# A change to a kernel

A Trainium2 kernel in Tile for eight cores. Each change is traced through the code before it is run; then its result is given, and at the end why.

## The reference

~~~python
import numpy as np
import jax
import jax.numpy as jnp
def _softmax(x, axis=-1):
    return jax.nn.softmax(x, axis=axis)
def _gelu(x):
    return jax.nn.gelu(x, approximate=True)
def _silu(x):
    return jax.nn.silu(x)
def _sigmoid(x):
    return jax.nn.sigmoid(x)
def _layernorm(x, axis=-1, eps=1e-05):
    m = jnp.mean(x, axis=axis, keepdims=True)
    v = jnp.var(x, axis=axis, keepdims=True)
    return (x - m) / jnp.sqrt(v + eps)
def _scatter_add(tgt, idx, src, axis=0):
    return tgt.at[idx].add(src)
def _segment_sum(src, seg, n):
    return jax.ops.segment_sum(src, seg, n)
kernel_name = 'mk_sandwich_d1_jaxref_r8_0c12e7'
def setup_float32(seed: int=0):
    np.random.seed(seed)
    _w = jnp.asarray
    def _L0_attn_setup():
        import jax, jax.numpy as jnp
        import numpy as np
        B, S, D, H = (2, 256, 128, 16)
        HD = D // H
        LN_EPS = 1e-05
        key = jax.random.key(0)
        ks = jax.random.split(key, 8)
        inv = 1.0 / np.sqrt(D)
        return {'embedded': jax.random.normal(ks[0], (B, S, D), dtype=jnp.float32), 'Wq': jax.random.normal(ks[1], (D, D), dtype=jnp.float32) * inv, 'bq': jax.random.normal(ks[2], (D,), dtype=jnp.float32) * 0.01, 'Wk': jax.random.normal(ks[3], (D, D), dtype=jnp.float32) * inv, 'bk': jax.random.normal(ks[4], (D,), dtype=jnp.float32) * 0.01, 'Wv': jax.random.normal(ks[5], (D, D), dtype=jnp.float32) * inv, 'bv': jax.random.normal(ks[6], (D,), dtype=jnp.float32) * 0.01, 'gamma': jnp.ones((D,), dtype=jnp.float32), 'beta': jnp.zeros((D,), dtype=jnp.float32)}
    _L0_attn_in = _L0_attn_setup()
    def _L0_ffn_setup():
        import jax, jax.numpy as jnp
        import numpy as np
        EPS = 1e-08
        def _ternary_linear(x, w):
            alpha = jnp.mean(jnp.abs(w))
            w_t = jnp.sign(w) * (jnp.abs(w) > 0.5 * alpha).astype(w.dtype)
            w_q = w + jax.lax.stop_gradient(w_t - w)
            d = x.shape[-1]
            rms = jnp.sqrt(jnp.sum(x * x, axis=-1, keepdims=True)) / jnp.sqrt(jnp.asarray(d, x.dtype))
            x_norm = x / (rms + EPS)
            return jnp.einsum('bsd,fd->bsf', x_norm, w_q)
        key = jax.random.key(0)
        k1, k2, k3 = jax.random.split(key, 3)
        d_model, d_ff = (128, 512)
        B, S = (4, 512)
        x = jax.random.normal(k1, (B, S, d_model), dtype=jnp.float32)
        w_up = jax.random.normal(k2, (d_ff, d_model), dtype=jnp.float32) * 0.02
        w_down = jax.random.normal(k3, (d_model, d_ff), dtype=jnp.float32) * 0.02
        return {'x': x, 'w_up': w_up, 'w_down': w_down}
    _L0_ffn_in = _L0_ffn_setup()
    _d = {'L0_attn_embedded': _L0_attn_in['embedded'], 'L0_attn_Wq': _L0_attn_in['Wq'], 'L0_attn_bq': _L0_attn_in['bq'], 'L0_attn_Wk': _L0_attn_in['Wk'], 'L0_attn_bk': _L0_attn_in['bk'], 'L0_attn_Wv': _L0_attn_in['Wv'], 'L0_attn_bv': _L0_attn_in['bv'], 'L0_attn_gamma': _L0_attn_in['gamma'], 'L0_attn_beta': _L0_attn_in['beta'], 'L0_ffn_w_up': _L0_ffn_in['w_up'], 'L0_ffn_w_down': _L0_ffn_in['w_down']}
    _x0 = _d['L0_attn_embedded']
    _d['L0_attn_embedded'] = jax.random.normal(jax.random.fold_in(jax.random.key(0), 1), (16, 512, 128), dtype=_x0.dtype)
    del _x0
    return _d
def reference_float32(L0_attn_embedded, L0_attn_Wq, L0_attn_bq, L0_attn_Wk, L0_attn_bk, L0_attn_Wv, L0_attn_bv, L0_attn_gamma, L0_attn_beta, L0_ffn_w_up, L0_ffn_w_down):
    def _L0_attn_ref(embedded, Wq, bq, Wk, bk, Wv, bv, gamma, beta):
        import jax, jax.numpy as jnp
        import numpy as np
        B, S, D, H = (2, 256, 128, 16)
        HD = D // H
        LN_EPS = 1e-05
        b, s, d = embedded.shape
        q = embedded @ Wq.T + bq
        k = embedded @ Wk.T + bk
        v = embedded @ Wv.T + bv
        q = q.reshape(b, s, H, HD).transpose(0, 2, 1, 3)
        k = k.reshape(b, s, H, HD).transpose(0, 2, 1, 3)
        v = v.reshape(b, s, H, HD).transpose(0, 2, 1, 3)
        qk = jnp.einsum('bhqd,bhkd->bhqk', q, k)
        qk = jnp.where(jnp.isnan(qk), -jnp.inf, qk)
        qk = qk / jnp.float32(np.sqrt(s))
        p = jax.nn.softmax(qk, axis=-1)
        p = jnp.where(jnp.isnan(p), 0.0, p)
        v = jnp.where(jnp.isnan(v), 0.0, v)
        mask = jnp.triu(jnp.ones((s, s), dtype=p.dtype), k=0)
        p = p * mask
        z = jnp.einsum('bhqk,bhkd->bhqd', p, v)
        z = z.reshape(b, s, d)
        x = embedded + z
        mu = jnp.mean(x, axis=-1, keepdims=True)
        var = jnp.mean(jnp.square(x - mu), axis=-1, keepdims=True)
        out = (x - mu) * jax.lax.rsqrt(var + LN_EPS) * gamma + beta
        return out
    def _L0_ffn_ref(x, w_up, w_down):
        import jax, jax.numpy as jnp
        import numpy as np
        EPS = 1e-08
        def _ternary_linear(x, w):
            alpha = jnp.mean(jnp.abs(w))
            w_t = jnp.sign(w) * (jnp.abs(w) > 0.5 * alpha).astype(w.dtype)
            w_q = w + jax.lax.stop_gradient(w_t - w)
            d = x.shape[-1]
            rms = jnp.sqrt(jnp.sum(x * x, axis=-1, keepdims=True)) / jnp.sqrt(jnp.asarray(d, x.dtype))
            x_norm = x / (rms + EPS)
            return jnp.einsum('bsd,fd->bsf', x_norm, w_q)
        h = jax.nn.gelu(_ternary_linear(x, w_up), approximate=False)
        return _ternary_linear(h, w_down)
    x = L0_attn_embedded
    x = x + _layernorm(_L0_attn_ref(_layernorm(x, axis=-1), L0_attn_Wq, L0_attn_bq, L0_attn_Wk, L0_attn_bk, L0_attn_Wv, L0_attn_bv, L0_attn_gamma, L0_attn_beta), axis=-1)
    x = x + _layernorm(_L0_ffn_ref(_layernorm(x, axis=-1), L0_ffn_w_up, L0_ffn_w_down), axis=-1)
    return x
_drawn_inputs = setup_float32
def setup_float32(seed=0):
    import zlib
    import numpy as np
    out = dict(_drawn_inputs(seed))
    spreads = {'L0_attn_gamma': (1.0, 0.2), 'L0_attn_beta': (0.0, 0.1)}
    factors = {'L0_attn_Wq': 8.0,
     'L0_attn_bq': 33.687,
     'L0_attn_Wk': 8.0,
     'L0_attn_bk': 64.0,
     'L0_attn_Wv': 3.872,
     'L0_attn_bv': 36.002}
    for name, (base, spread) in spreads.items():
        noise = np.random.default_rng([zlib.crc32(name.encode()), seed]).standard_normal(out[name].shape)
        drawn = base * np.exp(spread * noise) if base else spread * noise
        out[name] = jnp.asarray(drawn.astype(out[name].dtype))
    for name, factor in factors.items():
        out[name] = (out[name] * factor).astype(out[name].dtype)
    return out
def setup_inputs():
    return {k: jnp.asarray(v).astype(jnp.bfloat16) for k, v in setup_float32(0).items()}
def reference(**inputs):
    out = reference_float32(**{k: v.astype(jnp.float32) for k, v in inputs.items()})
    return jax.tree.map(lambda v: v.astype(jnp.bfloat16), out)
~~~

## The kernel

This version passes the check below.

~~~python
import numpy as np
from concourse import mybir
import concourse.bass as bass
F32 = mybir.dt.float32
BF = mybir.dt.bfloat16
AF = mybir.ActivationFunctionType
OP = mybir.AluOpType
AX = mybir.AxisListType
ET = mybir.EngineType
NB = 2
S = 512
SCALE = float(1.0 / np.sqrt(512.0))
SHIFT_C = 0.45
SHIFT_0 = 28.0 * float(np.sqrt(512.0))
LN_EPS = 1e-5
RMS_EPS = 1e-8
DEN_LO, DEN_HI = 1e-30, 1e35
NEG = -1e30
BIG = 3e38
SQ_EPS = float(np.sqrt(LN_EPS))
def input_shard_spec():
    return {"L0_attn_embedded": (("core_a", "core_b", "hbm"), None, None)}
def kernel(tc, ins, outs):
    nc = tc.nc
    from contextlib import ExitStack
    with ExitStack() as st:
        sb = st.enter_context(tc.sbuf_pool(name="sb", bufs=1))
        wk = st.enter_context(tc.sbuf_pool(name="wk", bufs=4))
        pp = st.enter_context(tc.sbuf_pool(name="pp", bufs=8))
        ps_s = st.enter_context(tc.psum_pool(name="ps_s", bufs=3))
        ps_z = st.enter_context(tc.psum_pool(name="ps_z", bufs=1))
        ps_m = st.enter_context(tc.psum_pool(name="ps_m", bufs=1))
        _body(tc, nc, ins, outs, sb, wk, pp, ps_s, ps_z, ps_m)
def _body(tc, nc, ins, outs, sb, wk, pp, ps_s, ps_z, ps_m):
    V, A, P, T = nc.vector, nc.scalar, nc.gpsimd, nc.tensor
    U16 = mybir.dt.uint16
    ins = {k_: v_[tuple(slice(None) for _ in v_.shape)] for k_, v_ in ins.items()}
    x = ins["L0_attn_embedded"]
    out = outs[0][:, :, :]
    x_sb = sb.tile([128, 4, 2, 128], BF, name="x_sb")
    wn = {nm: sb.tile([128, 128], BF, name=nm) for nm in ("Wk", "Wq", "Wv")}
    rows = sb.tile([1, 3, 128], BF, name="rows")
    gb = sb.tile([128, 2, 128], BF, name="gb")
    wup = sb.tile([128, 4, 128], BF, name="wup")
    wdn = sb.tile([128, 512], BF, name="wdn")
    for g, q_ in ((0, nc.sync), (1, nc.scalar)):
        q_.dma_start(out=x_sb[:, g].rearrange("p e f -> p (e f)"),
                     in_=x[0, 256 * g:256 * g + 256, :].rearrange("(p e) f -> p (e f)", e=2))
    nc.sync.dma_start(out=wn["Wk"][:], in_=ins["L0_attn_Wk"])
    nc.scalar.dma_start(out=wn["Wq"][:], in_=ins["L0_attn_Wq"])
    for i, nm in enumerate(("bq", "bk", "bv")):
        nc.sync.dma_start(out=rows[:, i, :], in_=ins["L0_attn_" + nm][None, :])
    nc.sync.dma_start(out=wn["Wv"][:], in_=ins["L0_attn_Wv"])
    nc.sync.dma_start(out=x_sb[:, 2:4].rearrange("p g e f -> p g (e f)"),
                      in_=x[1].rearrange("(g p e) f -> p g (e f)", p=128, e=2))
    for i, nm in enumerate(("gamma", "beta")):
        nc.sync.dma_start(out=gb[:, i, :], in_=ins["L0_attn_" + nm].partition_broadcast(128))
    nc.sync.dma_start(out=wup[:], in_=ins["L0_ffn_w_up"].rearrange("(c p) d -> p c d", p=128))
    nc.sync.dma_start(out=wdn[:], in_=ins["L0_ffn_w_down"])
    ident = sb.tile([128, 128], BF, name="ident")
    ones_f = sb.tile([128, 128], F32, name="ones_f")
    ones_b = sb.tile([128, 128], BF, name="ones_b")
    hmask = sb.tile([128, 16], F32, name="hmask")
    blk = sb.tile([128, 16, 8], F32, name="blk")
    den_w = sb.tile([128, 48], BF, name="den_w")
    c_mh = sb.tile([128, 8], F32, name="c_mh")
    c_ph = sb.tile([128, 8], F32, name="c_ph")
    mk01 = sb.tile([128, 2, 64], BF, name="mk01")
    c_ve = sb.tile([128, 2, 2], F32, name="c_ve")
    c_eps = sb.tile([128, 8], F32, name="c_eps")
    padr = sb.tile([1, 2, 4, 32], BF, name="padr")
    padq = sb.tile([1, 2, 2, 160], BF, name="padq")
    wqT = sb.tile([128, 128], BF, name="wqT")
    wvT = sb.tile([128, 128], BF, name="wvT")
    wqP = sb.tile([128, 2, 2, 160], BF, name="wqP")
    wkP = sb.tile([128, 2, 4, 32], BF, name="wkP")
    selK = sb.tile([128, 2, 2, 160], BF, name="selK")
    bcol = sb.tile([128, 10], F32, name="bcol")
    wupT = sb.tile([128, 512], BF, name="wupT")
    wdT = sb.tile([128, 4, 128], BF, name="wdT")
    xl = sb.tile([128, 4, 2, 128], BF, name="xl")
    x1p = sb.tile([128, 4, 2, 128], F32, name="x1p")
    cst = sb.tile([128, 4, 2], F32, name="cst")
    xnT = sb.tile([128, 4, 2, 128], BF, name="xnT")
    fin = [sb.tile([128, 260 if u == 3 else 256], BF, name=f"fin{u}") for u in range(4)]
    fl = sb.tile([128, 4, 2, 17], BF, name="fl")
    hT = [sb.tile([128, 4, 2, 128], BF, name=f"hT{u}") for u in range(4)]
    xlT = [sb.tile([128, 512], BF, name=f"xlT{b}") for b in range(NB)]
    qT = [sb.tile([128, 4, 512], BF, name=f"qT{b}") for b in range(NB)]
    kT = [sb.tile([128, 2, 512], BF, name=f"kT{b}") for b in range(NB)]
    qab = [sb.tile([128, 512], BF, name=f"qab{b}") for b in range(NB)]
    V1 = [sb.tile([128, 64, 48], BF, name=f"V1_{b}") for b in range(NB)]
    V0 = [sb.tile([128, 64, 48], BF, name=f"V0_{b}") for b in range(NB)]
    ev = [sb.tile([128, 8, 256 if i < 3 else 128 if i == 3 else 130], BF, name=f"ev{i}") for i in range(5)]
    esl = (slice(16, 48), slice(0, 32))
    def qsl(t_, t):
        g, hb = t // 2, t % 2
        return t_[:, g, hb, 16 - 16 * hb:144 - 16 * hb]
    def m_tile(shape, dt):
        return ps_m.tile(shape, dt, name="m", tag="m")
    def s_tile(shape, dt):
        return ps_s.tile(shape, dt, name="S", tag="S")
    free = {"V": 0.0, "P": 0.0}
    def pick(v, p):
        return ("V", v) if free["V"] + v <= free["P"] + p + 100 else ("P", p)
    def eng(c):
        return V if c[0] == "V" else P
    def bn(dst, srcs):
        n = len(srcs)
        bss = [wk.tile([128, 6], F32, name=f"bs{i}") for i in range(n)]
        for i in range(n):
            yield "V", 202, ((1,) if i == 0 else ())
            V.bn_stats(bss[i][:], srcs[i])
        for i in range(n):
            yield "V", 75, (n,)
            V.bn_aggr(dst[i], bss[i][:])
    def prep_stats(b, pre):
        mv = wk.tile([128, 4, 2], F32, name="mv")
        rs = wk.tile([128, 4], F32, name="rs")
        for i in (0, 2):
            yield from bn([mv[:, i, :], mv[:, i + 1, :]], [x_sb[:, 2 * b + i // 2, e, :] for e in range(2)])
            yield "P", 144, (1,)
            P.tensor_tensor(rs[:, i:i + 2], mv[:, i:i + 2, 1], c_eps[:, 0:2], op=OP.add)
            yield "P", 664, (1,)
            P.tensor_tensor(rs[:, i:i + 2], rs[:, i:i + 2], c_mh[:, 0:2], op=OP.pow)
        for i in range(4):
            yield "V", 223, ((7,) if i == 0 else (9,) if i == 1 else (3,) if i == 2 else ())
            V.tensor_scalar(xl[:, 2 * b + i // 2, i % 2, :], x_sb[:, 2 * b + i // 2, i % 2, :],
                            mv[:, i, 0:1], rs[:, i:i + 1], op0=OP.subtract, op1=OP.mult)
        yield "M", 600, (1,), 430
        xo = xlT[b][:].rearrange("f (g p e) -> f g e p", g=2, e=2)
        if pre:
            tp = [s_tile([128, 2, 128], BF) for _ in range(2)]
            for i in range(4):
                T.transpose(tp[i // 2][:, i % 2, :], xl[:, 2 * b + i // 2, i % 2, :], ident[:])
            V.tensor_copy(xo[:, 0], tp[0][:])
            A.copy(xo[:, 1], tp[1][:])
        else:
            tp = m_tile([128, 2, 2, 128], BF)
            for i in range(4):
                T.transpose(tp[:, i // 2, i % 2, :], xl[:, 2 * b + i // 2, i % 2, :], ident[:])
            V.tensor_copy(xo, tp[:])
    def xq(b, e0, e1):
        return xlT[b][:].rearrange("f (c e r) -> f e c r", e=2, r=16)[:, e0:e1]
    def do_qab(b, e0, e1, mk, act):
        n = 256 * (e1 - e0)
        q0 = mk([128, n], F32)
        T.matmul(q0[:], wqT[:], xq(b, e0, e1), start=True, stop=True)
        o = qab[b][:, 256 * e0:256 * e1]
        if act:
            A.activation(o, q0[:], AF.Abs, bias=bcol[:, 6:7], scale=1.0)
        else:
            V.tensor_scalar(o, q0[:], bcol[:, 6:7], None, op0=OP.add)
            V.tensor_scalar(o.bitcast(U16), o.bitcast(U16), 0x7FFF, None, op0=OP.bitwise_and)
    def do_k(b, g, mk, act):
        k0 = mk([128, 512], F32)
        T.matmul(k0[:], wkP[:, g], xlT[b][:], start=True, stop=True)
        if act:
            A.activation(kT[b][:, g, :], k0[:], AF.Identity, bias=bcol[:, 4 + g:5 + g], scale=1.0)
        else:
            V.tensor_scalar(kT[b][:, g, :], k0[:], bcol[:, 4 + g:5 + g], None, op0=OP.add)
    def do_q(b, t, e0, e1, mk, act):
        n = 256 * (e1 - e0)
        q1 = mk([128, n], F32)
        T.matmul(q1[:], qsl(wqP, t), xq(b, e0, e1), start=True, stop=False)
        T.matmul(q1[:], qsl(selK, t), qab[b][:, 256 * e0:256 * e1], start=False, stop=True)
        o = qT[b][:, t, 256 * e0:256 * e1]
        if act:
            A.activation(o, q1[:], AF.Identity, bias=bcol[:, t:t + 1], scale=1.0)
        else:
            V.tensor_scalar(o, q1[:], bcol[:, t:t + 1], None, op0=OP.add)
    def do_v(b, mk):
        v0 = mk([128, 4, 128], F32)
        T.matmul(v0[:], ones_b[0:1, :], rows[:, 2:3, :].broadcast_to([1, 4, 128]), start=True, stop=False, skip_group_check=True)
        for j in range(4):
            T.matmul(v0[:, j, :], xlT[b][:, 128 * j:128 * j + 128], wvT[:], start=False, stop=True, skip_group_check=True)
        V.tensor_copy(V1[b][:, :, 16:24], v0[:].rearrange("p j (h d) -> p (j h) d", d=8))
    def do_v0(b):
        V.tensor_copy(V0[b][:, :, 16:24], V1[b][:, :, 16:24])
    def rest0():
        yield "M", 950, (), 1000
        wp2 = m_tile([128, 128], BF)
        T.transpose(wp2[:], wn["Wv"][:], ident[:])
        V.tensor_copy(wvT[:], wp2[:])
        do_v(0, m_tile)
        yield "V", 202, (1,)
        do_v0(0)
        yield "M", 660, (), 300
        do_qab(0, 1, 2, m_tile, False)
        for t in range(2):
            yield "M", 392, (t + 1,), 430
            do_q(0, t, 1, 2, m_tile, False)
        yield "M", 658, (), 430
        do_k(0, 1, m_tile, False)
        for t in range(2, 4):
            yield "M", 658, (), 860
            do_q(0, t, 0, 2, m_tile, False)
    def proj1a():
        yield "M", 990, (1,), 430
        do_qab(1, 0, 2, m_tile, False)
        yield "M", 598, (), 860
        do_v(1, m_tile)
        yield "V", 202, (1,)
        do_v0(1)
        yield "M", 658, (), 430
        do_k(1, 0, m_tile, False)
        for t in range(2):
            yield "M", 658, (), 860
            do_q(1, t, 0, 2, m_tile, False)
    def proj1b():
        yield "M", 658, (), 430
        do_k(1, 1, m_tile, False)
        for t in range(2, 4):
            yield "M", 658, (), 860
            do_q(1, t, 0, 2, m_tile, False)
    def prep_ffn_w():
        ws = ((wup[:].rearrange("p c d -> p (c d)"), "u"), (wdn[:], "d"))
        asum = wk.tile([128, 2], F32, name="asum")
        for i, (w2, nm) in enumerate(ws):
            yield "V", 602, ()
            V.tensor_reduce(asum[:, i:i + 1], w2, axis=AX.X, op=OP.add, apply_absolute_value=True)
        yield "M", 140, (1,), 100
        tp = m_tile([128, 2], F32)
        T.matmul(tp[:], ones_f[:], asum[:], start=True, stop=True)
        thr = wk.tile([128, 2, 2], F32, name="thr")
        V.tensor_scalar(thr[:, 0, :], tp[:], 0.5 / 65536.0, None, op0=OP.mult)
        V.tensor_scalar(thr[:, 1, :], tp[:], -0.5 / 65536.0, None, op0=OP.mult)
        for i, (w2, nm) in enumerate(ws):
            lt = wk.tile([128, 512], BF, name="lt")
            wt = wk.tile([128, 512], BF, name="wt")
            yield "V", 263, (1,)
            V.tensor_scalar(lt[:], w2, thr[:, 1, i:i + 1], None, op0=OP.is_lt)
            yield "V", 663, (1,)
            V.scalar_tensor_tensor(wt[:], w2, thr[:, 0, i:i + 1], lt[:], op0=OP.is_gt, op1=OP.subtract)
            yield "M", 331, (1,), 430
            pt = m_tile([128, 4, 128], BF)
            for c in range(4):
                T.transpose(pt[:, c, :], wt[:, 128 * c:128 * c + 128], ident[:])
            if nm == "u":
                V.tensor_copy(wupT[:].rearrange("d (c f) -> d c f", c=4), pt[:])
            else:
                V.tensor_copy(wdT[:], pt[:])
    POW = {1: 505, 2: 664, 4: 983}
    def chain(u, es, zt):
        e0, e1 = es[0], es[-1] + 1
        E = e1 - e0
        R = range(E)
        den = zt[:].rearrange("p r (e s) -> p e r s", e=2)[:, e0:e1, :, 8]
        zv = zt[:].rearrange("p r (e s) -> p e r s", e=2)[:, e0:e1]
        rec = wk.tile([128, E, 16], F32, name="rec")
        a = wk.tile([128, E, 128], F32, name="a")
        yield "V", 69 + 100 * E, ()
        V.reciprocal(rec[:], den)
        c = pick(69 + 133 * E, 40 + 290 * E)
        yield *c, (1,)
        eng(c).tensor_tensor(a[:].rearrange("p e (r d) -> p e r d", d=8), zv[:, :, :, 0:8],
                             rec[:].rearrange("p e (r o) -> p e r o", o=1).broadcast_to([128, E, 16, 8]), op=OP.mult)
        c = pick(69 + 133 * E, 40 + 290 * E)
        yield *c, (1,)
        eng(c).tensor_tensor(a[:], a[:], xl[:, u, e0:e1, :], op=OP.add)
        mv = wk.tile([128, 3, E, 2], F32, name="cmv")
        ve = wk.tile([128, 4, E], F32, name="cve")
        rs = wk.tile([128, 4, E], F32, name="crs")
        o = wk.tile([128, E, 128], F32, name="o")
        yield from bn([mv[:, 0, e, :] for e in R], [a[:, e, :] for e in R])
        yield "P", 143, (1,)
        P.tensor_tensor(ve[:, 0, :], mv[:, 0, :, 1], c_eps[:, 0:E], op=OP.add)
        yield "P", POW[E], (1,)
        P.tensor_tensor(rs[:, 0, :], ve[:, 0, :], c_mh[:, 0:E], op=OP.pow)
        for e in R:
            yield "V", 263, (E + 2,)
            V.scalar_tensor_tensor(o[:, e, :], a[:, e, :], mv[:, 0, e, 0:1], gb[:, 0, :], op0=OP.subtract, op1=OP.mult)
        for e in R:
            yield "V", 263, (E, E + 1 + e)
            V.scalar_tensor_tensor(o[:, e, :], o[:, e, :], rs[:, 0, e:e + 1], gb[:, 1, :], op0=OP.mult, op1=OP.add)
        yield from bn([mv[:, 1, e, :] for e in R], [o[:, e, :] for e in R])
        yield "P", 143, (1,)
        P.tensor_tensor(ve[:, 1, :], mv[:, 1, :, 1], c_eps[:, 0:E], op=OP.add)
        yield "P", POW[E], (1,)
        P.tensor_tensor(rs[:, 1, :], ve[:, 1, :], c_mh[:, 0:E], op=OP.pow)
        for e in R:
            yield "V", 263, (1 + e,)
            V.scalar_tensor_tensor(x1p[:, u, e0 + e, :], o[:, e, :], rs[:, 1, e:e + 1], x_sb[:, u, e0 + e, :], op0=OP.mult, op1=OP.add)
        yield from bn([mv[:, 2, e, :] for e in R], [x1p[:, u, e0 + e, :] for e in R])
        yield "P", 146, (1,)
        P.tensor_tensor(ve[:, 2:4, :], mv[:, 2:3, :, 1].broadcast_to([128, 2, E]), c_ve[:, :, 0:E], op=OP.add)
        yield "P", POW[2 * E], (1,)
        P.tensor_tensor(rs[:, 2:4, :], ve[:, 2:4, :], c_ph[:, 0:2 * E].rearrange("p (a e) -> p a e", a=2), op=OP.pow)
        yield "V", 70, ()
        V.tensor_tensor(cst[:, u, e0:e1], mv[:, 1, :, 0], rs[:, 1, :], op=OP.mult)
        lim = wk.tile([128, E, 16], F32, name="lim")
        yield "P", 150, ()
        P.tensor_scalar(lim[:], den, DEN_LO, DEN_HI, op0=OP.max, op1=OP.min)
        yield "P", 150, (1,)
        P.tensor_tensor(fl[:, u, e0:e1, 0:16], lim[:], den, op=OP.subtract)
        yield "P", 110, (3,)
        P.tensor_tensor(fl[:, u, e0:e1, 16], cst[:, u, e0:e1], cst[:, u, e0:e1], op=OP.subtract)
        rr = wk.tile([128, E], F32, name="rr")
        yield "V", 70, (5,)
        V.scalar_tensor_tensor(rr[:], rs[:, 3, :], RMS_EPS, rs[:, 2, :], op0=OP.mult, op1=OP.add)
        yield "V", 80, (1,)
        V.reciprocal(rr[:], rr[:])
        xn = wk.tile([128, E, 128], BF, name="xn")
        for e in R:
            yield "V", 256, (1 + e,)
            V.tensor_scalar(xn[:, e, :], x1p[:, u, e0 + e, :], mv[:, 2, e, 0:1], rr[:, e:e + 1], op0=OP.subtract, op1=OP.mult)
        yield "M", 65 + 67 * E, (1,), 107 * E
        tp = m_tile([128, E, 128], BF)
        for e in R:
            T.transpose(tp[:, e, :], xn[:, e, :], ident[:])
        V.tensor_copy(xnT[:, u, e0:e1, :], tp[:])
    def flags():
        fr = wk.tile([128, 1], F32, name="fr")
        yield "V", 130, ()
        V.tensor_scalar(fl[:], fl[:], 0.0, None, op0=OP.not_equal)
        yield "V", 200, (1,)
        V.tensor_reduce(fr[:], fl[:].rearrange("p u e s -> p (u e s)"), axis=AX.X, op=OP.max)
        yield "M", 65, (1,), 60
        tp = m_tile([128, 1], F32)
        T.matmul(tp[:], ones_f[:], fr[:], start=True, stop=True)
        V.tensor_copy(fin[3][:, 256:258], tp[:].broadcast_to([128, 2]))
    def ffn_up(u, es):
        e0, e1 = es[0], es[-1] + 1
        hp = s_tile([128, 4, e1 - e0, 128], F32)
        for c in range(4):
            T.matmul(hp[:, c], wupT[:, 128 * c:128 * c + 128], xnT[:, u, e0:e1, :], start=True, stop=True)
        return hp
    def gelu(u, es, hp):
        A.activation(hT[u][:, :, es[0]:es[-1] + 1, :], hp[:], AF.Gelu)
    def ffn(u, es, tail, send):
        e0, e1 = es[0], es[-1] + 1
        E = e1 - e0
        R = range(E)
        yield "G", 0, (1,)
        gelu(u, es, ffn_up(u, es))
        h = hT[u]
        hs = wk.tile([128, 4, E, 128], BF, name="hs")
        if tail:
            A.activation(hs[:], h[:, :, e0:e1, :], AF.Square)
            yield "S", 0, (1,), 520 * E
            y = s_tile([128, E, 129], F32)
        else:
            for e in R:
                c = pick(335, 1110)
                yield *c, (1 + e,)
                eng(c).tensor_tensor(hs[:, :, e], h[:, :, e0 + e], h[:, :, e0 + e], op=OP.mult)
            yield "H", 0, (E + 1,), 860
            y = m_tile([128, E, 129], F32)
        for e in R:
            for c in range(4):
                T.matmul(y[:, e, 0:128], h[:, c, e0 + e, :], wdT[:, c, :], start=(c == 0), stop=(c == 3))
        mv = wk.tile([128, E, 2], F32, name="ymv")
        yield "S" if tail else "H", 0, ((1,) if tail else (1, 2)), 220 * E
        for e in R:
            for c in range(4):
                T.matmul(y[:, e, 128:129], hs[:, c, e, :], ones_b[:, 0:1], start=(c == 0), stop=(c == 3))
        ms = wk.tile([128, E], F32, name="ms")
        rm = wk.tile([128, E], F32, name="rm")
        ry = wk.tile([128, E], F32, name="ry")
        yield "V", 67, (1,)
        V.tensor_scalar(ms[:], y[:, :, 128], 1.0 / 512.0, None, op0=OP.mult)
        yield "P", POW[E], (1,)
        P.tensor_tensor(rm[:], ms[:], c_ph[:, 0:E], op=OP.pow)
        yield "P", 152, (1,)
        P.tensor_scalar(rm[:], rm[:], RMS_EPS, SQ_EPS, op0=OP.add, op1=OP.mult)
        yield "P", 146, (1,)
        P.tensor_tensor(rm[:], rm[:], rm[:], op=OP.mult)
        bss = [wk.tile([128, 6], F32, name=f"bs{e}") for e in R]
        for e in R:
            yield "V", 198, ()
            V.bn_stats(bss[e][:], y[:, e, 0:128])
        for e in R:
            yield "V", 75, (E,)
            V.bn_aggr(mv[:, e, :], bss[e][:])
        yield "P", 144, (1,)
        P.tensor_tensor(rm[:], rm[:], mv[:, :, 1], op=OP.add)
        yield "P", POW[E], (1,)
        P.tensor_tensor(ry[:], rm[:], c_mh[:, 0:E], op=OP.pow)
        last = (u, e0) == (3, 1)
        yo = wk.tile([128, E, 128], F32, name="yo")
        cc = wk.tile([128, E], F32, name="cc")
        yield "V", 70, (1,)
        V.tensor_tensor(cc[:], mv[:, :, 0], ry[:], op=OP.mult)
        if last:
            yield "V", 263, ()
            V.scalar_tensor_tensor(yo[:, 0, :], y[:, 0, 0:128], ry[:, 0:1], x1p[:, u, e0, :], op0=OP.mult, op1=OP.add)
            yield "V", 70, ()
            V.tensor_tensor(cc[:], cc[:], cst[:, u, e0:e1], op=OP.add)
            yield "V", 196, (1,)
            V.tensor_scalar(fin[u][:, 128:256], yo[:, 0, :], cc[:, 0:1], None, op0=OP.subtract)
        else:
            yield "V", 70, (1,)
            V.tensor_tensor(cc[:], cc[:], cst[:, u, e0:e1], op=OP.add)
            for e in R:
                yield "F" if (e == E - 1 and not tail) else "V", 319, (1 + e,)
                V.tensor_scalar(yo[:, e, :], y[:, e, 0:128], ry[:, e:e + 1], cc[:, e:e + 1], op0=OP.mult, op1=OP.subtract)
            c = pick(69 + 133 * E, 90 + 295 * E)
            yield *c, (1,)
            eng(c).tensor_tensor(fin[u][:, 128 * e0:128 * e1].rearrange("p (e f) -> p e f", f=128), yo[:], x1p[:, u, e0:e1, :], op=OP.add)
        send(u, es)
    pairs = [(b, g, e, j) for b in range(NB) for g in range(2) for e in range(2) for j in range(4)]
    s_of, p_of, pm_of, z_of = {}, {}, {}, {}
    def scores(m):
        b, g, e, j = pairs[m]
        s = [s_tile([128, 2, 2, 256], F32) for _ in range(2)]
        s_of[m] = s
        if m > 5:
            T.matmul(s[0][:, 0].rearrange("p a q -> p (a q)"), ident[:], xlT[0][:], start=True, stop=True)
        for hb in range(2):
            for hh in range(4):
                T.matmul(s[hh // 2][:, hh % 2, hb, :], kT[b][32 * hh:32 * hh + 32, g, 128 * j:128 * j + 128],
                         qT[b][32 * hh:32 * hh + 32, 2 * g + hb, 256 * e:256 * e + 256], start=True, stop=True)
    def expo(m, pr):
        b, g, e, j = pairs[m]
        p = pp.tile([128, 2, 2, 256], BF, name="P")
        p_of[m, pr] = p
        A.activation(p[:], s_of[m][pr][:], AF.Exp, bias=0.0, scale=SCALE)
    def mask(m, pr, on):
        b, g, e, j = pairs[m]
        p = p_of[m, pr]
        pm = pp.tile([128, 4, 64], BF, name="Pm")
        pm_of[m, pr] = pm
        if on == "V":
            V.tensor_tensor(pm[:], p[:].rearrange("p a h q -> p (a h) q")[:, :, 64 * j:64 * j + 64],
                            mk01[:, e:e + 1, :].broadcast_to([128, 4, 64]), op=OP.mult)
            return
        P.affine_select(pm[:].rearrange("p u (c r) -> p u c r", r=16),
                        p[:].rearrange("p a h q -> p (a h) q")[:, :, 64 * j:64 * j + 64].rearrange("p u (c r) -> p u c r", r=16),
                        pattern=[[0, 4], [-32, 4], [-1, 16]], compare_op=OP.is_ge, fill=0.0,
                        base=-16 * e, channel_multiplier=1)
    def pv(m):
        b, g, e, j = pairs[m]
        u = 2 * b + g
        if u not in z_of:
            z_of[u] = ps_z.tile([128, 2, 256], F32, name="Z", tag="Z")
        z = z_of[u]
        for hh in range(4):
            T.matmul(z[32 * hh:32 * hh + 32, :, 64 * j:256], den_w[:, esl[e]], p_of[m, hh // 2][:, hh % 2, :, 64 * j:256],
                     start=(j == 0 and e == 0), stop=False, skip_group_check=True)
        for hb in range(2):
            if j:
                for hh in range(4):
                    T.matmul(z[32 * hh:32 * hh + 32, hb, 0:64 * j], V1[b][:, 16 * j + 8 * g + 2 * hh + hb, esl[e]],
                             p_of[m, hh // 2][:, hh % 2, hb, 0:64 * j], start=False, stop=False, skip_group_check=True)
        for hb in range(2):
            for hh in range(4):
                T.matmul(z[32 * hh:32 * hh + 32, hb, 64 * j:64 * j + 64], V0[b][:, 16 * j + 8 * g + 2 * hh + hb, esl[e]],
                         pm_of[m, hh // 2][:, 2 * (hh % 2) + hb, :], start=False, stop=(j == 3), skip_group_check=True)
    def z_transpose(u):
        zt = wk.tile([128, 16, 32], F32, name="zt")
        V.transpose(zt[:], z_of[u][:].rearrange("p h (c r) -> p r h c", r=16))
        return zt
    ov = out.rearrange("(r b) (g p e) f -> b g p r (e f)", b=2, p=128, e=2)
    ov3 = out.rearrange("(r b) (g p e) f -> b g e p r f", b=2, p=128, e=2)
    with tc.collective(replica_groups=[list(range(8))], shared_outs=[e_[:] for e_ in ev], sems=5) as coll, \
            tc.manual_schedule(engines={ET.PE, ET.Activation, ET.DVE, ET.Pool}):
        def send(u, es):
            i = u + es[0]
            if i == 4:
                if not jobs["c3", E0].done:
                    finish(jobs["c3", E0])
                finish(jobs["fl"])
            src = fin[u][:, 128 * es[0]:258 if i == 4 else 128 * es[-1] + 128]
            coll.remote_dma_broadcast_einops(ev[i][:], src, remote_sem=coll.sems[i], repeat="R p f -> S p R f")
            coll.wait_inc(coll.sems[i], 16, acquire=[ev[i][:]])
            nc.sync.dma_start(out=ov[u // 2, u % 2] if len(es) == 2 else ov3[u // 2, u % 2, es[0]],
                              in_=ev[i][:, :, 0:128] if i == 4 else ev[i][:])
        A.preload_act_table(AF.Exp)
        P.memset(ones_b[:], 1.0)
        P.affine_select(ident[:], ones_b[:], pattern=[[-1, 128]], compare_op=OP.is_equal, fill=0.0, base=0, channel_multiplier=1)
        V.memset(ones_f[:], 1.0)
        P.affine_select(hmask[:], ones_f[:, 0:16], pattern=[[-8, 16]], compare_op=OP.is_ge, fill=0.0, base=0, channel_multiplier=1)
        P.affine_select(hmask[:], hmask[:], pattern=[[8, 16]], compare_op=OP.is_ge, fill=0.0, base=7, channel_multiplier=-1)
        P.memset(c_mh[:], -0.5)
        P.memset(c_ph[:], 0.5)
        P.memset(c_eps[:], LN_EPS)
        P.memset(c_ve[:, 0, :], 0.0)
        P.memset(c_ve[:, 1, :], LN_EPS)
        P.memset(V0[0][:].rearrange("p a c -> p (a c)").bitcast(F32), 0.0)
        P.memset(den_w[:], 0.0)
        P.memset(den_w[:, 24:25], 1.0)
        V.memset(V1[0][:].rearrange("p a c -> p (a c)").bitcast(F32), 0.0)
        V.memset(V1[0][:, :, 24:25], 1.0)
        V.memset(padr[:].rearrange("p q a b -> p (q a b)"), 0.0)
        V.memset(padq[:].rearrange("p q a b -> p (q a b)"), 0.0)
        V.memset(wkP[:].rearrange("p a b c -> p (a b c)"), 0.0)
        V.memset(wqP[:].rearrange("p a b c -> p (a b c)"), 0.0)
        V.memset(selK[:].rearrange("p a b c -> p (a b c)"), 0.0)
        V.tensor_copy(blk[:], hmask[:].rearrange("p (h o) -> p h o", o=1).broadcast_to([128, 16, 8]))
        for e in range(2):
            P.affine_select(mk01[:, e, :].rearrange("p (c r) -> p c r", r=16), ones_b[:, 0:64].rearrange("p (c r) -> p c r", r=16),
                            pattern=[[-32, 4], [-1, 16]], compare_op=OP.is_ge, fill=0.0, base=-16 * e, channel_multiplier=1)
        def v_zero(b, W_):
            yield "P", 1308, ()
            W_.memset(V1[b][:].rearrange("p a c -> p (a c)").bitcast(F32), 0.0)
            yield "P", 283, ()
            W_.memset(V1[b][:, :, 24:25], 1.0)
            yield "P", 1308, ()
            W_.memset(V0[b][:].rearrange("p a c -> p (a c)").bitcast(F32), 0.0)
        P.memset(padq[:, :, :, 16:144].rearrange("p g hb (hh s) -> p (g hb) hh s", s=32)[:, :, :, 8], -SHIFT_0)
        P.memset(padr[:, :, :, 8:9], 1.0)
        P.memset(padr[:, :, :, 24:25], 1.0)
        wp = s_tile([128, 3, 128], BF)
        for i, nm in enumerate(("Wk", "Wq")):
            T.transpose(wp[:, i, :], wn[nm][:], ident[:])
        sq = wk.tile([128, 128], F32, name="sq")
        ss = wk.tile([128, 1], F32, name="ss")
        A.activation(sq[:], wn["Wk"][:], AF.Square, accum_out=ss[:])
        A.copy(wqT[:], wp[:, 1, :])
        for g in range(2):
            A.copy(wkP[:, g].rearrange("p hh (hb s) -> p hh hb s", hb=2)[:, :, :, 0:8],
                   wp[:, 0, 64 * g:64 * g + 64].rearrange("p (hh hb d) -> p hh hb d", hb=2, d=8))
        for g in range(2):
            A.copy(wqP[:, g, :, 16:144].rearrange("p hb (hh s) -> p hb hh s", s=32)[:, :, :, 0:8],
                   wp[:, 1, 64 * g:64 * g + 64].rearrange("p (hh hb d) -> p hb hh d", hb=2, d=8))
        bp = m_tile([128, 10], F32)
        T.matmul(bp[:, 9:10], blk[:].rearrange("p h d -> p (h d)"), ss[:], start=True, stop=True)
        ps0 = prep_stats(0, True)
        for _ in range(13):
            next(ps0)
        nf = wk.tile([128, 3], F32, name="nf")
        V.tensor_copy(nf[:, 2:3], bp[:, 9:10])
        P.tensor_tensor(nf[:, 0:1], nf[:, 2:3], c_ph[:, 0:1], op=OP.pow)
        P.tensor_scalar(nf[:, 1:2], nf[:, 0:1], -SHIFT_C, None, op0=OP.mult)
        for g in range(2):
            P.tensor_scalar(selK[:, g, :, 16:144].rearrange("p hb (hh s) -> p hb hh s", s=32)[:, :, :, 8],
                            hmask[:, 8 * g:8 * g + 8].rearrange("p (hh hb) -> p hb hh", hb=2), nf[:, 1:2], None, op0=OP.mult)
        for g in range(2):
            A.copy(padr[:, g].rearrange("p hh (hb s) -> p hh hb s", hb=2)[:, :, :, 0:8],
                   rows[:, 1, 64 * g:64 * g + 64].rearrange("p (hh hb d) -> p hh hb d", hb=2, d=8))
            A.copy(padq[:, g, :, 16:144].rearrange("p hb (hh s) -> p hb hh s", s=32)[:, :, :, 0:8],
                   rows[:, 0, 64 * g:64 * g + 64].rearrange("p (hh hb d) -> p hb hh d", hb=2, d=8))
        for _ in ps0:
            pass
        for t in range(4):
            T.matmul(bp[:, t:t + 1], qsl(padq, t), ones_b[0:1, 0:1], start=True, stop=True)
        for g in range(2):
            T.matmul(bp[:, 4 + g:5 + g], padr[:, g].rearrange("p a b -> p (a b)"), ones_b[0:1, 0:1], start=True, stop=True)
        T.matmul(bp[:, 6:7], rows[:, 0, :], ones_b[0:1, 0:1], start=True, stop=True)
        V.tensor_copy(bcol[:, 0:7], bp[:, 0:7])
        do_qab(0, 0, 1, s_tile, True)
        k0 = s_tile([128, 512], F32)
        T.matmul(k0[:], wkP[:, 0], xlT[0][:], start=True, stop=True)
        V.tensor_scalar(kT[0][:, 0, 0:128], k0[:, 0:128], bcol[:, 4:5], None, op0=OP.add)
        do_q(0, 0, 0, 1, s_tile, True)
        do_q(0, 1, 0, 1, m_tile, False)
        V.tensor_scalar(kT[0][:, 0, 128:512], k0[:, 128:512], bcol[:, 4:5], None, op0=OP.add)
        LAT = {("V", "V"): 130, ("V", "P"): 155, ("P", "V"): 75, ("P", "P"): 106}
        st_ = {"m": 0.0, "lock": None, "gelu": False, "now": 0.0}
        queues = [[], [], [], []]
        class Job:
            def __init__(self, gen):
                self.gen, self.done, self.n, self.ends = gen, False, 0, [("P", 0.0)] * 12
                self.born = st_["now"]
                self.desc = next(gen, None)
            def start(self):
                kind, cost, deps = self.desc[0:3]
                e_ = kind if kind in "VP" else "V"
                t_ = self.born
                for d in deps:
                    pe, pt = self.ends[-d]
                    t_ = max(t_, pt + LAT[pe, e_])
                if kind in "VP":
                    return max(t_, free[kind])
                if kind == "F":
                    return max(t_, free["V"])
                return max(t_, st_["now"])
            def blocked(self):
                kind = self.desc[0]
                if kind == "G":
                    return not st_["gelu"]
                if kind in "MH" and kind != "S":
                    if st_["lock"] not in (None, self):
                        return True
                    if st_["lock"] is None and st_["m"] > st_["now"] + 300:
                        return True
                return False
            def run(self):
                kind, cost = self.desc[0:2]
                t_ = self.start()
                if kind in "VP":
                    end = t_ + cost
                    free[kind] = end
                elif kind == "F":
                    end = free["V"] = t_ + cost
                    st_["lock"] = None
                    st_["m"] = end
                elif kind == "G":
                    end = t_ + 1300
                else:
                    pe_end = t_ + self.desc[3] + 200
                    end = pe_end
                    if cost:
                        end = free["V"] = max(free["V"], pe_end) + cost
                    if kind == "M":
                        st_["m"] = end
                    elif kind == "H":
                        st_["lock"] = self
                self.ends.append((kind if kind in "VP" else "V", end))
                self.n += 1
                self.desc = next(self.gen, None)
                if self.desc is None:
                    self.done = True
                    for q in queues:
                        if self in q:
                            q.remove(self)
        def work(now, lead=904):
            st_["now"] = now
            for k_ in free:
                free[k_] = max(free[k_], now)
            while True:
                cand = [(job.start(), p_, job) for p_, q in enumerate(queues) for job in q if not job.blocked()]
                if not cand:
                    return
                first = min(c[0] for c in cand)
                if first >= now + lead:
                    return
                job = min((c for c in cand if c[0] <= first + 60), key=lambda c: (c[1], c[0]))[2]
                if job.desc[0] in "MHS" and job.start() > now + 400 and not st_["gelu"]:
                    rest = [c for c in cand if c[2] is not job and c[2].desc[0] not in "MHS" and c[0] < now + lead]
                    if not rest:
                        return
                    job = min(rest, key=lambda c: (c[0], c[1]))[2]
                job.run()
        def finish(job, n=99):
            while not job.done and job.n < n:
                (st_["lock"] if st_["lock"] and job.desc[0] in "MH" else job).run()
        def do_mask(m, pr, now):
            late = m >= len(pairs) - 2
            if late or max(free["V"], now + 150) + 202 < max(free["P"], now + 150) + 449 - 400:
                free["V"] = max(free["V"], now + 150) + 202
                mask(m, pr, "V")
            else:
                free["P"] = max(free["P"], now + 150) + 449
                mask(m, pr, "P")
        ready_tiles = {u: set() for u in range(4)}
        def chain_then(u, es, zt):
            yield from chain(u, es, zt)
            ready_tiles[u] |= set(es)
            if u == 3 and len(ready_tiles[u]) == 2:
                jobs["fl"] = Job(flags())
                queues[1].append(jobs["fl"])
            if u == 3:
                queues[0 if es == E1 else 2].append(Job(ffn(u, es, True, send)))
            elif len(ready_tiles[u]) == 2:
                jobs["f", u] = Job(ffn(u, BOTH, u == 2, send))
                queues[3].append(jobs["f", u])
        def prep1():
            yield from v_zero(1, P)
            yield from prep_stats(1, False)
            yield from proj1a()
        N = len(pairs)
        BOTH, E0, E1 = (0, 1), (0,), (1,)
        SPLIT = (3,)
        jobs = {"rest0": Job(rest0()), "p1a": Job(prep1())}
        queues[0] += [jobs["rest0"], jobs["p1a"]]
        now = 0.0
        mid = False
        scores(0)
        for m in range(N):
            if m >= 8 and jobs["p1a"].done and "p1b" not in jobs:
                jobs["p1b"], jobs["ffw"] = Job(proj1b()), Job(prep_ffn_w())
                queues[2] += [jobs["p1b"], jobs["ffw"]]
            domid = False
            if m + 1 == 4:
                finish(jobs["rest0"], 5)
            if m + 1 == 8:
                finish(jobs["rest0"])
            if m + 1 == 16:
                finish(jobs["p1a"])
            if m + 1 == 24:
                finish(jobs["p1b"])
            expo(m, 0)
            if m:
                do_mask(m - 1, 1, now)
            if m >= 18 and not mid and jobs["ffw"].done and ("f", 1) in jobs:
                mid = domid = True
            if m + 1 < N and not domid:
                scores(m + 1)
            if m < N - 1:
                work(now, 904 if m < N - 2 else 300)
            now += 904
            expo(m, 1)
            do_mask(m, 0, now)
            if domid:
                for u in range(2):
                    jobs["f", u].run()
                scores(m + 1)
                now += 4374
            if m == 2:
                finish(jobs["rest0"], 2)
            if m == N - 1:
                do_mask(m, 1, now + 904)
            for n in ([m - 2] if m >= 2 else []) + ([m - 1, m] if m == N - 1 else []):
                pv(n)
                b, g, e, j = pairs[n]
                u = 2 * b + g
                if j == 3 and (e == 1 or u in SPLIT):
                    es = (e,) if u in SPLIT else BOTH
                    st_["now"] = free["V"] = max(free["V"], now + (500 if n < N - 1 else 1800)) + 730
                    jobs[f"c{u}", es] = Job(chain_then(u, es, z_transpose(u)))
                    queues[0 if n == N - 1 else 1].append(jobs[f"c{u}", es])
            if m < N - 1:
                work(now, 904 if m < N - 2 else 300)
            now += 904
        st_["gelu"] = True
        while any(queues):
            work(now, 400)
            now += 400
    fsum = sb.tile([1, 1], F32, name="fsum")
    fint = sb.tile([1, 1], mybir.dt.int32, name="fint")
    V.tensor_reduce(fsum[:], ev[4][0:1, :, 128], axis=AX.X, op=OP.add)
    V.tensor_copy(fint[:], fsum[:])
    bad = nc.values_load(fint[0:1, 0:1], min_val=0, max_val=1024)
    def clean(dst, src, op, lim):
        n = 1024
        raw = wk.tile([128, n], F32, name="raw", bufs=1)
        ok = wk.tile([128, n], mybir.dt.uint8, name="ok", bufs=1)
        V.tensor_copy(raw[:], src)
        if lim is None:
            V.tensor_tensor(ok[:], raw[:], raw[:], op=op)
        else:
            V.tensor_scalar(ok[:], raw[:], lim, None, op0=op)
        V.memset(dst, NEG)
        V.copy_predicated(dst, ok[:], raw[:])
    def slow():
        V.memset(padq[:, :, :, 16:144].rearrange("p g hb (hh s) -> p (g hb) hh s", s=32)[:, :, :, 8], 0.0)
        bz = m_tile([128, 4], F32)
        for t in range(4):
            T.matmul(bz[:, t:t + 1], qsl(padq, t), ones_b[0:1, 0:1], start=True, stop=True)
        bcz = sb.tile([128, 4], F32, name="bcz")
        V.tensor_copy(bcz[:], bz[:])
        mxT = sb.tile([128, 4, 4, 128], BF, name="mxT")
        zero8 = sb.tile([128, 64, 8], BF, name="zero8")
        V.memset(zero8[:], 0.0)
        for b in range(NB):
            for w_ in (V1[b], V0[b]):
                vv = wk.tile([128, 64, 8], BF, name="vv", bufs=1)
                nv = wk.tile([128, 64, 8], mybir.dt.uint8, name="nv", bufs=1)
                V.tensor_copy(vv[:], w_[:, :, 16:24])
                V.tensor_tensor(nv[:], vv[:], vv[:], op=OP.not_equal)
                V.copy_predicated(vv[:], nv[:], zero8[:])
                V.tensor_copy(w_[:, :, 16:24], vv[:])
            V.memset(mxT[:], 0.0)
            for t in range(4):
                for final in range(2):
                    q1 = m_tile([128, 512], F32)
                    T.matmul(q1[:], qsl(wqP, t), xq(b, 0, 2), start=True, stop=not final, skip_group_check=True)
                    if final:
                        for i in range(4):
                            T.matmul(q1[:, 128 * i:128 * i + 128], mxT[:, t, i, :], ident[:], start=False, stop=True, skip_group_check=True)
                    V.tensor_scalar(qT[b][:, t, :], q1[:], bcz[:, t:t + 1], None, op0=OP.add)
                    if final:
                        continue
                    for i in range(4):
                        for h2 in range(2):
                            s_ = s_tile([128, 2, 512], F32)
                            for a_ in range(2):
                                hh = 2 * h2 + a_
                                T.matmul(s_[:, a_], qT[b][32 * hh:32 * hh + 32, t, 128 * i:128 * i + 128],
                                         kT[b][32 * hh:32 * hh + 32, t // 2, :], start=True, stop=True)
                            sf = wk.tile([128, 1024], F32, name="sf", bufs=1)
                            clean(sf[:], s_[:].rearrange("p a k -> p (a k)"), OP.is_equal, None)
                            mx = wk.tile([128, 2], F32, name="mx")
                            V.tensor_reduce(mx[:], sf[:].rearrange("p (a k) -> p a k", a=2), axis=AX.X, op=OP.max)
                            V.tensor_scalar(mx[:], mx[:], BIG, -BIG, op0=OP.min, op1=OP.max)
                            V.tensor_scalar(mxT[:, t, i, :].rearrange("p (h2 s) -> p h2 s", s=32)[:, 2 * h2:2 * h2 + 2, 16 * (t % 2) + 8],
                                            mx[:], -1.0, None, op0=OP.mult)
            for m in range(16 * b, 16 * b + 16):
                scores(m)
                for pr in range(2):
                    sf = wk.tile([128, 1024], F32, name="sf", bufs=1)
                    clean(sf[:], s_of[m][pr][:].rearrange("p a h q -> p (a h q)"), OP.is_le, BIG)
                    p = pp.tile([128, 2, 2, 256], BF, name="P")
                    p_of[m, pr] = p
                    A.activation(p[:].rearrange("p a h q -> p (a h q)"), sf[:], AF.Exp, bias=0.0, scale=SCALE)
                    mask(m, pr, "P")
                pv(m)
                if m % 8 == 7:
                    u = m // 8
                    zt = z_transpose(u)
                    dv = zt[:].rearrange("p r (e s) -> p (r e) s", e=2)[:, :, 8]
                    V.tensor_scalar(dv, dv, 1e-38, None, op0=OP.max)
                    for _ in chain(u, (0, 1), zt):
                        pass
                    for _ in ffn(u, (0, 1), True, lambda u_, es_: None):
                        pass
        with tc.collective(replica_groups=[list(range(8))], shared_outs=[e_[:] for e_ in ev], sems=1) as coll:
            for i in range(5):
                u = min(i, 3)
                src = fin[u][:, 0:256] if i < 3 else fin[u][:, 0:128] if i == 3 else fin[u][:, 128:258]
                coll.remote_dma_broadcast_einops(ev[i][:], src, remote_sem=coll.sems[0], repeat="R p f -> S p R f")
            coll.wait_inc(coll.sems[0], 80, acquire=[e_[:] for e_ in ev])
        for i in range(5):
            u = min(i, 3)
            nc.sync.dma_start(out=ov[u // 2, u % 2] if i < 3 else ov3[u // 2, u % 2, i - 3],
                              in_=ev[i][:, :, 0:128] if i == 4 else ev[i][:])
    z_of.clear()
    with tc.If(bad > 0):
        slow()
~~~

## The check

Each version is built for the chip and then run in the instruction-level simulator with its race detector on. The run must end, and the outputs must be finite and agree with the reference within bounds. A version can fail by a data race, a semaphore race, a deadlock, NaN or inf, wrong values, a read of memory that it has not written, or a refusal by the build. The simulator fills memory that was never written with NaN and refuses most reads of bytes that still belong to an earlier tile. Tile gives a tile its slot at its first write; tiles of one tag take their slots in the order in which the code first writes them, while other ready work may be reordered; a deadlock over slots is found when the kernel is built.

## Change 1, to the kernel above

~~~diff
--- before.py
+++ after.py
@@ -11,7 +11,7 @@
 S = 512
 SCALE = float(1.0 / np.sqrt(512.0))
 SHIFT_C = 0.45
-SHIFT_0 = 28.0 * float(np.sqrt(512.0))
+SHIFT_0 = 140.0 * float(np.sqrt(512.0))
 LN_EPS = 1e-5
 RMS_EPS = 1e-8
 DEN_LO, DEN_HI = 1e-30, 1e35
~~~

### Trace

1. Single hunk: the constant `SHIFT_0` goes from 28·√512 (about 633.6) to 140·√512 (about 3167.8). It is read once, in `P.memset(padq[...][:, :, :, 8], -SHIFT_0)`, and reaches `bcol[:, 0:4]` through `bp`. No shape, bank, tag, semaphore or index changes.

2. Where the value goes. `T.matmul(bp[:, t:t + 1], qsl(padq, t), ones_b[0:1, 0:1], ...)` places -SHIFT_0 on row 8 of each head slot. `do_q` adds it to `qT`. The matching row of `kT` is 1.0, from `P.memset(padr[:, :, :, 8:9], 1.0)` and its twin at 24. Every score of a query therefore gains one constant, and `expo` scales it: exp now carries e^-140 instead of e^-28. In bf16 the value rounds to about -3168. Rounding of `qT` row 8 is common to all keys of a query, so it cancels in the softmax.

3. Does exp still give usable numbers? Wq and Wk are scaled by 8, so q and k elements have deviation near 8. A product over 8 dims divided by 22.6 has deviation near 8, and a row maximum is about 24. The `selK` term subtracts about 0.45·‖q‖₁, about 23. The row maximum thus lands near -28 before the change and near -139 after it. The smallest fp32 subnormal is about e^-103, so practically every P element becomes 0. A row would need an excess of about 36 to stay above zero.

4. The chain on such a row: `den` is 0, `V.reciprocal(rec[:], den)` gives inf, and 0·inf gives NaN in `a`. NaN runs through `o`, `x1p`, `xn`, `hT` and `fin`. The first stores to `out` are therefore bad. Is this final? The code has a second path guarded by `bad`.

5. Does the guard see it? `lim` = max(0, 1e-30) = 1e-30, and `lim - den` = 1e-30, representable in bf16. `not_equal` 0.0 gives 1. The `cst - cst` entry is NaN, and its comparison with 0 also gives 1. The max is 1 on each partition; the `ones_f` matmul gives 128; `fin[3][:, 256:258]` holds 128 exactly in bf16. Eight cores sum to 1024. `values_load(..., max_val=1024)` admits exactly this, so `tc.If(bad > 0)` is taken on all cores alike, which the second collective needs.

6. Does `slow` still carry the constant? `V.memset(padq[...8], 0.0)` clears it, and `bcz` is formed from the cleared row, not from `bcol`. `qT` is rebuilt with `bcz` and `wqP`, and in the final pass `mxT`, without `bcol`. Row maxima from `clean(...)` go to `mxT` column 32·hh + 16·(t%2) + 8, the row that `qsl` gives that head: for hb = 1 the slice starts at 0, so the head begins at local 16. `kT` was computed with `bcol[:, 4+g]`, which SHIFT_0 never enters.

7. Can NaN survive from the first pass? `xl`, `xlT`, `kT`, `V1`, `V0`, `x_sb` and `wupT`/`wdT` come before the softmax and are finite. `z_of.clear()` forces a fresh Z whose first matmul has `start=True`. `chain(u, (0, 1), zt)` rewrites `x1p`, `cst` and `xnT`; `ffn` rewrites `hT` and `fin`. With es = (0, 1), u = 3 is not `last`, so all 256 columns of `fin[3]` are written; columns 256:258 keep the finite flag.

8. Numbers in `slow`: the row maximum is near 0 after subtraction, so `den` is about 1 or more and 1e-38 never binds. Rounding of the maximum to bf16 shifts a row by a few tenths at most, common to all keys.

9. Ending: five broadcasts at 16 each meet `wait_inc(coll.sems[0], 80, ...)`, and five stores overwrite all of `out`: 0..2 whole tiles, 3 and 4 the halves of the last. Tile orders these against the earlier stores. Would a NaN in intermediate tiles alone stop the run? The stated condition names the outputs, which are finite at the end; a stricter finite check on each instruction is the remaining risk.

10. Weighing: synchronisation and space are untouched. The fast path is expected to collapse to NaN on every row, the flag to count 1024, and the fallback to replace every output. The riskiest access is the inf in `rec` and the NaN passing on to `fin`; the line that closes it is `with tc.If(bad > 0): slow()`. A pass is forecast, with NaN on the way as the alternative.

Verdict before the run: it passes the check (chance of passing: 62 in 100).

### Result

The version produced NaN or inf.

~~~text
concourse.bass_interp.WorkerFailure: Worker process crashed during simulation: 1 (exit code 1), 2 (exit code 1), 3 (exit code 1), 4 (exit code 1), 5 (exit code 1), 6 (exit code 1), 7 (exit code 1), 8 (exit code 1)
Worker 1 raised bass_rust.NonfiniteError: rec_708 has 32672 nonfinite elements, 99.70703125%
(The other workers' errors are in this exception's `raised`, and on stderr.)
~~~

## Trying a fix

Step 4 found this fault: `rec_708` is its reciprocal of a zero `den`. The 32672 elements are 99.707% of the 128·2·16·8 read by the broadcast multiply. The repair must bound the divisor, keeping `SHIFT_0` and leaving `den` itself for the flag.

~~~diff
--- before.py
+++ after.py
@@ -251,5 +251,6 @@
         a = wk.tile([128, E, 128], F32, name="a")
         yield "V", 69 + 100 * E, ()
-        V.reciprocal(rec[:], den)
+        V.tensor_scalar(rec[:], den, DEN_LO, None, op0=OP.max)
+        V.reciprocal(rec[:], rec[:])
         c = pick(69 + 133 * E, 40 + 290 * E)
         yield *c, (1,)
~~~

A zero `den` now gives 1e30, and 0·1e30 is 0, so `a` is `xl` and the first pass stays finite. `lim - den` still reads the raw `den`, so the flag reaches 1024 and `slow` replaces every output. There the denominators are near 1 or more, so the bound is idle. The new risk is the fallback arm itself, now taken: its second collective, its races and its values. No tile is added. Chance of passing: 66 in 100.

The patched version passed the check.

The run confirms that the lower bound on the divisor stops the infinity; it does not show that `slow()` ran, and the patched version was not run on a chip. The fault is cured, though the exponentials still underflow and the result rests on the fallback. That the message counts `rec` through the broadcast of the multiply is a likely reading. By the code the flag and the final outputs come out the same without the patch, so what it changes is that the first pass stays finite and the checker does not stop it. Given up is the 1e-38 floor in `slow()`, now overruled by 1e-30. Computing `lim` first and taking the reciprocal of `lim` would also serve.

## Why change 1 failed

The deciding rule is the one that the message shows: a nonfinite intermediate that a later arithmetic instruction reads as a float, here `rec` in the broadcast multiply, raises `NonfiniteError`, before `tc.If(bad > 0)` can replace anything. The exponentials are stored in `P`, a BF tile whose smallest subnormal is 2^-133, about e^-92, so those near e^-139 become 0. At 28, step 3's estimate puts a typical `den` near e^-28, far above 1e-30.

On a chip only the checker objects: the flag comes from `den`, 0 and finite, and `slow()` rewrites every output (not run).

The trace in hindsight. Step 9 went wrong. It asked whether an intermediate alone stops the run, answered "The stated condition names the outputs", and left a stricter check as "the remaining risk", although step 4 had already derived the inf. The check's list of failures has "NaN or inf" with no limit to the outputs, and a later rescue cannot undo a stop at the first inf.

Step 3 took the fp32 limit e^-103, but `p = pp.tile([128, 2, 2, 256], BF, name="P")` sets the cut near e^-92, so a row needs an excess of about 47, not 36. Step 10's "every row" is not refuted by the few finite reciprocals: `bn` in `chain` takes its statistics over all of a row, 16 queries of one head, so one NaN among them spoils the whole row. The fallback reasoning in steps 5, 6 and 8 agrees with the patched version, which by the code still enters `slow()`. In that version the first pass has no NaN left for step 7 to trace. No second fault was shown.

To carry over. When a change to a softmax shift can empty a denominator, check the reciprocal itself for inf under the checker's rule on intermediates, before counting on a guarded fallback; take the underflow limit from the dtype of the stored exponentials.
